# A change to a kernel

A Trainium2 kernel in raw Bass. Each change is traced through the code before it is run; then its result is given, and at the end why.

## The inputs

From the reference program:

~~~python
kernel_name = 'mk_xattn_seq_d4_seqx_r8_57d083'
~~~

The reference program's inputs, by name, type and shape:

~~~text
x: float32 [4, 256, 256]
ctx_2048: float32 [4, 256, 256]
mask_BxS2_bf1: bool [4, 256]
mask_Bx1xSxS2_ff0: float32 [4, 1, 256, 256]
L0_xattn_ln1_scale: float32 [256]
L0_xattn_ln1_offset: float32 [256]
L0_xattn_wq1: float32 [256, 2048]
L0_xattn_bq1: float32 [2048]
L0_xattn_wk1: float32 [256, 2048]
L0_xattn_bk1: float32 [2048]
L0_xattn_wv1: float32 [256, 2048]
L0_xattn_bv1: float32 [2048]
L0_xattn_wo1: float32 [2048, 256]
L0_xattn_bo1: float32 [256]
L0_xattn_bias_k1: float32 [1, 1, 16, 128]
L0_xattn_bias_v1: float32 [1, 1, 16, 128]
L0_xattn_ln2_scale: float32 [256]
L0_xattn_ln2_offset: float32 [256]
L0_xattn_wq2: float32 [256, 2048]
L0_xattn_bq2: float32 [2048]
L0_xattn_wk2: float32 [256, 2048]
L0_xattn_bk2: float32 [2048]
L0_xattn_wv2: float32 [256, 2048]
L0_xattn_bv2: float32 [2048]
L0_xattn_wo2: float32 [2048, 256]
L0_xattn_bo2: float32 [256]
L0_xattn_bias_k2: float32 [1, 1, 16, 128]
L0_xattn_bias_v2: float32 [1, 1, 16, 128]
L0_xattn_ln_mlp_scale: float32 [256]
L0_xattn_ln_mlp_offset: float32 [256]
L0_xattn_w_fc1: float32 [256, 1024]
L0_xattn_b_fc1: float32 [1024]
L0_xattn_w_fc2: float32 [1024, 256]
L0_xattn_b_fc2: float32 [256]
L1_xattn_ln1_w: float32 [256]
L1_xattn_ln1_b: float32 [256]
L1_xattn_ln2_w: float32 [256]
L1_xattn_ln2_b: float32 [256]
L1_xattn_maa_x: float32 [256]
L1_xattn_maa_w1: float32 [256, 160]
L1_xattn_maa_w2: float32 [5, 32, 256]
L1_xattn_maa_stack: float32 [5, 256]
L1_xattn_time_decay: float32 [256]
L1_xattn_decay_w1: float32 [256, 64]
L1_xattn_decay_w2: float32 [64, 256]
L1_xattn_faaaa: float32 [32, 8]
L1_xattn_Wr: float32 [256, 256]
L1_xattn_Wk: float32 [256, 256]
L1_xattn_Wv: float32 [256, 256]
L1_xattn_Wg: float32 [256, 256]
L1_xattn_Wo: float32 [256, 256]
L1_xattn_gn_w: float32 [256]
L1_xattn_gn_b: float32 [256]
L1_xattn_ffn_maa_k: float32 [256]
L1_xattn_ffn_maa_r: float32 [256]
L1_xattn_ffn_Wk: float32 [256, 256]
L1_xattn_ffn_Wr: float32 [256, 256]
L1_xattn_ffn_Wv: float32 [256, 256]
L2_xattn_Wq: float32 [256, 256]
L2_xattn_Wk: float32 [256, 256]
L2_xattn_Wv: float32 [256, 256]
L2_xattn_Wo: float32 [256, 256]
L2_xattn_ln_gamma: float32 [256]
L2_xattn_ln_beta: float32 [256]
L2_xattn_gate: float32 [1]
L3_xattn_Wq: float32 [256, 256]
L3_xattn_bq: float32 [256]
L3_xattn_Wk: float32 [256, 64]
L3_xattn_bk: float32 [64]
L3_xattn_Wv: float32 [256, 64]
L3_xattn_bv: float32 [64]
L3_xattn_Wo: float32 [256, 256]
L3_xattn_bo: float32 [256]
L3_xattn_gamma: float32 [256]
L3_xattn_beta: float32 [256]
~~~

## The kernel

This version passes the check below. Parts that the changes do not touch are left out, as marked.

~~~python
from contextlib import ExitStack
import numpy as np
import concourse.bass as bass
from concourse import mybir
F32 = mybir.dt.float32
F32R = mybir.dt.float32r
U8 = mybir.dt.uint8
ALU = mybir.AluOpType
ACT = mybir.ActivationFunctionType
AX = mybir.AxisListType
P = 128
B, S, D = 4, 256, 256
TOK = B * S
NT = TOK // P
NC = D // P
# ... lines 16 to 19 left out
HALF = TOK // 2
# ... lines 21 to 34 left out
class Chip:
    def __init__(self, nc, stack):
        self.nc = nc
        def sb(name, shape, dt=F32):
            return stack.enter_context(nc.sbuf_tensor(name, shape, dt))
# ... lines 40 to 46 left out
        self.psum = stack.enter_context(nc.psum_tensor("psum", [P, 8, BANK], F32))
# ... lines 48 to 65 left out
class LayerNorm:
    def __init__(self, chip, stack, tag, rows, scale_of, offset_of, eps, hi=None, lo=None, plain=None, bank=0, room=None, moments=None):
        sb = lambda n, s: stack.enter_context(chip.nc.sbuf_tensor(f"{tag}_{n}", s, F32))
        self.tag, self.chip, self.rows, self.scale_of, self.offset_of, self.eps = tag, chip, rows, scale_of, offset_of, float(eps)
        self.hi, self.lo, self.plain, self.bank, self.ready = hi, lo, plain, bank, None
        self.xn, self.full = room if room else (sb("normed", [P, NT, D]), sb("full", [P, 4, BANK]) if hi is not None else None)
# ... lines 72 to 111 left out
    def tensor(self, pe):
        for n in range(4):
            half, c = n // 2, n % 2
# ... lines 115 to 118 left out
    def scalar(self, act):
        for n in range(4):
            half, c = n // 2, n % 2
# ... lines 122 to 130 left out
HT = HALF // P
# ... lines 132 to 140 left out
        at = order.index(behind) + 1
# ... lines 142 to 163 left out
def stage_layer0(chip, d, raw, prefetch):
    nc, ps = chip.nc, chip.psum
# ... lines 166 to 171 left out
    ORDER = layer0_orders()
# ... lines 173 to 179 left out
    with ExitStack() as st:
        sb = lambda n, s, t=F32: st.enter_context(nc.sbuf_tensor(f"a_{n}", s, t))
        sem = lambda n: chip.semaphore(f"a_{n}")
# ... lines 183 to 194 left out
        one = sb("ones", [P, 2])
# ... lines 196 to 201 left out
        bn, mv, ve, rstd = sb("ln_bn", [P, HT, 6]), sb("ln_mean_var", [P, HT, 2]), sb("ln_var_eps", [P, HT]), sb("ln_rstd", [P, HT])
# ... lines 203 to 225 left out
        two = lambda ap: ap.rearrange("p (b s) -> p b s", b=HB)
# ... lines 227 to 238 left out
        with nc.Block() as block:
            @block.sync
            def _(sp):
                def weights(n, j):
# ... lines 243 to 255 left out
                    dst = raw[n][:, :, :]
                    if j == LOOPS and n == 'v':
                        dst = dst.rearrange("p c (f n) -> p (c f) n", n=D)
# ... lines 259 to 363 left out
            def _(pe):
# ... lines 365 to 381 left out
                for i in range(-1, LOOPS + 1):
                    for s in ORDER[i]:
# ... lines 384 to 388 left out
                        if k == 'C':
                            half = i + 1
# ... lines 391 to 480 left out
                        if k == 'G':
# ... lines 482 to 485 left out
                            for j in range(2):
                                b, q = m % 2, j
                                for f in range(NF):
                                    lhs = [u_of(a, c, f)[:, b, q * P:(q + 1) * P] for a, c in ((q_hi, k_hi), (q_lo, k_lo))]
# ... lines 490 to 492 left out
            def _(act):
# ... lines 494 to 502 left out
                for i in range(-1, LOOPS + 1):
                    for s in act_order(ORDER[i]):
# ... lines 505 to 519 left out
                        elif k == 'C':
                            act.wait_ge(acc_full, n + 1)
                            act.activation(ctx_hi[:, m, (i + 1) * HALF:(i + 2) * HALF], acc(n), ACT.Copy).then_inc(acc_hi, 1)
                            if i < 0 and m == 1:
                                query_weights(0)
                        elif k == 'L':
                            e = event_of(i)
                            act.wait_ge(acc_free, n + 1)
                            act.activation(h_hi[:, m, e % 2 * HALF:(e % 2 + 1) * HALF], ln_full[:, m, :], ACT.Copy).then_inc(ln_hi, 1)
# ... lines 529 to 538 left out
                        elif k == 'V':
                            act.wait_ge(acc_full, n + 1)
                            act.activation(v_hi[:, m, :], acc(n), ACT.Copy).then_inc(acc_hi, 1)
# ... lines 542 to 552 left out
            def _(dve):
# ... lines 554 to 559 left out
                def moments_ahead(n, first, last):
# ... lines 561 to 568 left out
                    dve.tensor_scalar(next_ve[:, first:last], next_mv[:, first:last, 1], EPS0, None, ALU.add).then_inc(next_var, 1)
                def columns():
                    dve.wait_ge(vec_turned, 1)
                    dve.tensor_copy(chip.hvecs[:, :], ps[:, 4, 0:NHV]).then_inc(vec_ok, 1)
                    dve.tensor_copy(chip.vecs[:, :, :], ps[:, 2, 0:NC * NV].rearrange("p (c v) -> p c v", c=NC)).then_inc(vec_ok, 1)
# ... lines 574 to 591 left out
                def query_weights(j):
                    dve.wait_ge(q_rounded, j + 1)
                    if j < LOOPS:
                        dve.scalar_tensor_tensor(wlo['q'][:, :, :], raw['q'][:, :, :], C, whi['q'][:, :, :].bitcast(F32), ALU.mult, ALU.subtract).then_inc(split['q'], 1)
# ... lines 596 to 600 left out
                for i in range(-1, LOOPS + 1):
                    e = event_of(i)
                    t0 = e % 2 * HT
                    for s in dve_order(ORDER[i]):
# ... lines 605 to 618 left out
                        elif k == 'X':
# ... lines 620 to 626 left out
                            for j in (2 * m, 2 * m + 1):
                                dve.wait_ge(ln_stat, HT * e + j + 1)
                                dve.bn_aggr(mv[:, j, :], bn[:, j, :]).then_inc(ln_aggr, 1)
                            if m == 1:
                                dve.wait_ge(ln_aggr, HT * (e + 1))
                                dve.tensor_scalar(ve[:, :], mv[:, :, 1], EPS0, None, ALU.add).then_inc(ln_var, 1)
                        elif k == 'Y':
                            dve.wait_ge(ln_rstd, e + 1)
                            for j in (2 * m, 2 * m + 1):
                                dve.tensor_scalar(xn[:, j, :], chip.x[:, t0 + j, :], mv[:, j, 0:1], rstd[:, j:j + 1], ALU.subtract, ALU.mult).then_inc(ln_norm, 1)
                            if i < 0 and m == 1:
                                query_weights(0)
                        elif k == 'L':
# ... lines 640 to 643 left out
                            dve.tensor_scalar(ln_full[:, m, :], acc(n), chip.vec(name + '_scale', m), chip.vec(name + '_offset', m),
                                              ALU.mult, ALU.add).then_inc(acc_free, 1)
                            if m == 1 and e in (0, 5):
                                cols = slice(e % 2 * HALF, (e % 2 + 1) * HALF)
                                dve.wait_ge(ln_hi, 2 * e + 2)
                                dve.tensor_tensor(h_lo[:, 1, cols], ln_full[:, 1, :], h_hi[:, 1, cols].bitcast(F32), ALU.subtract).then_inc(h_ok, 1)
                        elif k == 'C':
                            cols = slice((i + 1) * HALF, (i + 2) * HALF)
# ... lines 652 to 675 left out
                        elif k == 'B':
# ... lines 677 to 686 left out
                        elif k == 'O':
                            rows = slice(half_of(i - 1) * HT + 2 * m, half_of(i - 1) * HT + 2 * m + 2)
                            dve.wait_ge(acc_full, n + 1)
                            dve.tensor_tensor(chip.x[:, rows, :], chip.x[:, rows, :], acc(n).rearrange("p (j n) -> p j n", j=2), ALU.add).then_inc(acc_free, 1)
                        elif k == 'F':
                            j = m + (8 if i == LOOPS else 0)
                            dst = [u_of(a, c, m) for a, c in ((q_hi, k_hi), (q_lo, k_lo))]
                            dve.wait_ge(acc_hi, HI[i, s] + 1)
                            dve.tensor_copy(dst[0], two(u[:, j % UB, :])).then_inc(acc_free, 1)
                            dve.wait_ge(acc_free, n + 1)
                            dve.tensor_tensor(dst[1], two(u[:, j % UB, :]), dst[0].bitcast(F32), ALU.subtract).then_inc(u_ok, 1)
                        elif k == 'G':
                            half = m // 2
                            rows = slice(half * HT + 2 * (m % 2), half * HT + 2 * (m % 2) + 2)
                            dve.wait_ge(acc_full, n + 1)
                            dve.wait_ge(b2_ok, half + 1)
# ... lines 703 to 707 left out
E1 = 256
H1, S1 = 32, 8
KM = 32
NMIX = 5
KD = 64
L1_WEIGHTS = ['Wr', 'Wk', 'Wv', 'Wg', 'Wo', 'ffn_Wk', 'ffn_Wr', 'ffn_Wv']
R1 = S + 1
def layer1_memory(chip, st, d, raw):
    nc = chip.nc
# ... lines 717 to 724 stand in the diff
    def load(sp):
        def go(dst, src):
            sp.dma_start(dst, src).then_inc(ld, 16)
            count[0] += 16
        for b in range(B):
# ... lines 730 to 738 stand in the diff
    return m, load
def stage_layer1(chip, m, xe, kT, vT, rT, wT, gT, make_ln, prefetch, ld_ctx):
    nc, ps = chip.nc, chip.psum
    w = m['w']
    HP = P // S1
    with ExitStack() as st:
        sb = lambda n, s, t=F32: st.enter_context(nc.sbuf_tensor(f"mix_{n}", s, t))
# ... lines 746 to 752 stand in the diff
        th = sb("th", [P, 2, BANK])
        same = sb("same_head", [P, P])
        dmask = sb("d_mask", [P, S1])
        spread = sb("spread", [P, S1, P], F32R)
        gather = sb("gather", [P, S1, P])
        centre = sb("centre", [P, P])
        v_hi, v_lo = sb("v_hi", [P, NC, B, R1 + 1], F32R), sb("v_lo", [P, NC, B, R1 + 1], F32R)
        state = sb("state", [P, 2, NC, B, S])
        epsc, one = sb("eps", [P, 1]), sb("one", [P, 1])
        next_stat, next_aggr, next_var = sem("next_stats"), sem("next_aggr"), sem("next_var_ok")
        cur = lambda c: xe[:, c, :, 1:R1]
        flat = lambda ap: ap.rearrange("p b s -> p (b s)")
        batches = lambda ap: ap.rearrange("p (b s) -> p b s", s=S)
# ... lines 766 to 785 stand in the diff
        (mats, dmask_ok, spread_ok, gather_ok, gather_low, centre_ok, ones_ok, th_more, gate_ok, mats_zero, v_hi_ok, v_lo_ok, uk_ok, ruk_ok, v_full, kv_ok, s0_ok, st_ok, z_ok, g_full, ru_full, ru_v, att_ok,
         sq_ok, var_full, log_ok, rstd_ok, gn_ok, gated, o_full, ru_read, x_ok) = (
            sem(n) for n in ("mats", "dmask_ok", "spread_ok", "gather_ok", "gather_low", "centre_ok", "ones_ok", "th_more", "gate_ok", "first_zero", "v_hi_ok", "v_lo_ok", "uk_ok", "ruk_ok", "v_full", "kv_ok", "s0_ok",
                             "states_ok", "z_ok", "gathered", "ru_full", "ru_v", "gn_read", "squared", "var_full",
                             "log_ok", "rstd_ok", "normed", "gated", "out_full", "ru_read", "x_ok"))
# ... lines 791 to 793 left out
        room = (mixed[:, 1].rearrange("p c (t n) -> p (c t) n", n=D), None)
        ln1, ln = make_ln(1)(st, bank=4, room=room, moments=chip.moments('x')), make_ln(2)(st, bank=4, room=room)
        ln.ready = (x_ok, 0)
        ch = lambda n: (n // 2, n % 2)
        half = lambda n: slice((n % 2) * HALF, (n % 2 + 1) * HALF)
        bh = lambda n: slice(2 * (n % 2), 2 * (n % 2) + 2)
        kv_of = lambda c: ps[:, 2 * c:2 * c + 2, :].rearrange("p h n -> p (h n)")
        cm_first, cm_shifted, cm_mixed, k_full, relu_ok, kk_ok, r_full, tanh_ok, o2_full, t_ok = (
            chip.semaphore(f"cm_{n}") for n in ("first", "shifted", "mixed", "k_full", "relu_ok", "kk_ok", "r_full", "tanh_ok", "v_full", "t_ok"))
        sx2, xr = wT, first
        xk = rT[:, :, :].rearrange("p c (b s) -> p c b s", s=S)
# ... lines 805 to 807 left out
        two = lambda q: slice(2 * q, 2 * q + 2)
        def channel_mix_vector(dve):
            def mix(dst, name, h):
                for c in range(NC):
                    dve.wait_ge(cm_shifted, 2 * h + c + 1)
                    dve.scalar_tensor_tensor(dst[:, c, two(h), :], sx2[:, c, two(h), :], chip.vec(name, c), xe[:, c, two(h), 1:R1], ALU.mult, ALU.add).then_inc(cm_mixed, 1)
            def square(c, h):
                dve.wait_ge(relu_ok, 2 * h + c + 1)
                n = 2 * c + h
                dve.scalar_tensor_tensor(kk[:, c, half(n)], ps[:, n, :], 0.0, kk[:, c, half(n)], ALU.max, ALU.mult).then_inc(kk_ok, 1)
# ... lines 818 to 829 left out
            for q in range(4):
                dve.wait_ge(o2_full, q + 1)
                dve.wait_ge(tanh_ok, q + 1)
                dve.scalar_tensor_tensor(gated_v[:, two(q), :], tanh_r[:, two(q), :], 1.0, ps[:, 2 * (q % 2) + q // 2, :].rearrange("p (j n) -> p j n", j=2), ALU.add, ALU.mult).then_inc(t_ok, 1)
                dve.wait_ge(t_ok, q + 1)
                dve.scalar_tensor_tensor(chip.x[:, two(q), :], gated_v[:, two(q), :], 0.5, chip.x[:, two(q), :], ALU.mult, ALU.add)
        def channel_mix_scalar(act):
            for h in range(2):
                for c in range(NC):
                    n = 2 * c + h
                    act.wait_ge(k_full, 2 * h + c + 1)
                    act.activation(kk[:, c, half(n)], ps[:, n, :], ACT.Relu).then_inc(relu_ok, 1)
                for q in (2 * h, 2 * h + 1):
                    act.wait_ge(r_full, q + 1)
                    act.activation(tanh_r[:, two(q), :], ps[:, 4 + q, :].rearrange("p (j n) -> p j n", j=2), ACT.Tanh, scale=0.5).then_inc(tanh_ok, 1)
        def channel_mix_tensor(pe):
            for h in range(2):
                pe.wait_ge(cm_mixed, 4 * h + 2)
                for c in range(NC):
                    n = 2 * c + h
                    for k in range(NC):
                        mm = pe.matmul(ps[:, n, :], w['ffn_Wk'][:, k, c * P:(c + 1) * P], flat(xk[:, k, two(h), :]), start=k == 0, stop=k == NC - 1)
# ... lines 852 to 854 left out
                for t in range(4 * h, 4 * h + 4):
                    for k in range(NC):
                        mm = pe.matmul(ps[:, 4 + t // 2, (t % 2) * D:(t % 2 + 1) * D], xr[:, k, t // 2, (t % 2) * P:(t % 2 + 1) * P], w['ffn_Wr'][:, k, :], start=k == 0, stop=k == NC - 1)
                    if t % 2:
                        mm.then_inc(r_full, 1)
            for t in range(NT):
# ... lines 861 to 863 left out
                for k in range(NC):
                    mm = pe.matmul(ps[:, 2 * (q % 2) + q // 2, (t % 2) * D:(t % 2 + 1) * D], kk[:, k, t * P:(t + 1) * P], w['ffn_Wv'][:, k, :], start=k == 0, stop=k == NC - 1)
                if t % 2:
                    mm.then_inc(o2_full, 1)
        with nc.Block() as block:
            block.sync(prefetch)
            @block.tensor
            def _(pe):
                def begin(key):
                    n, bank = num[key], bank_of(key)
                    prior = [i for i in range(n) if bank_of(uses[i][:2]) == bank]
                    if prior:
                        pe.wait_ge(act_free if uses[prior[-1]][2] == 'act' else dve_free, nth(prior[-1]))
                    return ps[:, bank, :]
                def product(key, weight, cols, src, rows=P):
                    out = begin(key)[0:rows, :]
                    for c in range(NC):
                        mm = pe.matmul(out, weight[:, c, cols], src(c), start=c == 0, stop=c == NC - 1)
                    mm.then_inc(full, 1)
                def spread_values(e, c):
                    if c == 0:
                        pe.wait_ge(spread_ok, e + 1)
                    if e == 0:
                        pe.wait_ge(v_lo_ok, c + 1)
# ... lines 888 to 894 stand in the diff
                        out = batches(ps[:, n, :])
                        pe.matmul(out, spread[:, e, :], v_hi[:, c, bh(n), 0:S], start=True, stop=False)
                        pe.matmul(out, spread[:, e, :], v_lo[:, c, bh(n), 0:S], start=False, stop=True).then_inc(v_full, 1)
                ln1.tensor(pe)
                for key in issue:
# ... lines 900 to 938 stand in the diff
                            pe.wait_ge(mix_dve, i + 1)
                            pe.wait_ge(mix_pool, i + 1)
                        product(key, w['W' + what[1]], slice((n // 2) * P, (n // 2 + 1) * P), lambda c: mixed[:, i % 3, c, half(n)])
                def gather_outputs(g, cs):
                    for c in cs:
                        pe.wait_ge(z_ok, NC * g + c + 1)
                        for n in (2 * c, 2 * c + 1):
                            mm = pe.matmul(ps[:, 4 + n, :], gather[:, g, :], z[g % 2][:, c, half(n)], start=g == 0, stop=g == S1 - 1)
                            if g == S1 - 1:
                                mm.then_inc(g_full, 1)
                    if g < S1 - 1 and 1 in cs:
                        mm.then_inc(g_full, 1)
                def gather_bonus(n):
                    if n == 0:
# ... lines 953 to 968 stand in the diff
                        gather_outputs(e - LATE, range(NC))
                    if e >= 5:
                        gather_bonus(e - 5)
                gather_bonus(3)
                gather_outputs(S1 - 2, range(NC))
                gather_outputs(S1 - 1, range(NC))
                for n in range(4):
                    pe.wait_ge(sq_ok, n + 1)
                    pe.matmul(ps[:, n, :], same[:, :], sq[:, n // 2, half(n)], start=True, stop=True).then_inc(var_full, 1)
                for t in range(NT):
# ... lines 979 to 983 left out
                    for c in range(NC):
                        mm = pe.matmul(ps[:, t // 2, (t % 2) * D:(t % 2 + 1) * D], z[0][:, c, t * P:(t + 1) * P], w['Wo'][:, c, :], start=c == 0, stop=c == NC - 1)
# ... lines 986 to 990 left out
            def _(dve):
                for h in range(2):
                    ln1.normalise(dve, h)
                dve.tensor_copy(xe[:, :, :, 0:1], chip.vecs[:, :, PREV + B:PREV + 2 * B].unsqueeze(3)).then_inc(shifted, 1)
                dve.wait_ge(shifted, 1)
                for h in range(2):
# ... lines 997 to 999 left out
                    for c in range(NC):
                        dve.wait_ge(shifted, NC * h + c + 2)
                        dve.scalar_tensor_tensor(first[:, c, two(h), :], sx[:, c, two(h), :], chip.vec('L1_xattn_maa_x', c), xe[:, c, two(h), 1:R1], ALU.mult, ALU.add).then_inc(first_ok, 1)
# ... lines 1003 to 1005 left out
                for e in range(S1):
                    dve.tensor_scalar(spread[:, e, :], same[:, :], dmask[:, e:e + 1], None, ALU.mult).then_inc(spread_ok, 1)
                dve.scalar_tensor_tensor(centre[:, :], same[:, :], -1.0 / S1, chip.ident[:, :], ALU.mult, ALU.add).then_inc(centre_ok, 1)
                for e in range(S1):
                    dve.tensor_scalar(gather[:, e, :], same[:, :], -1.0 / S1, None, ALU.mult).then_inc(gather_low, 1)
                for e in range(S1):
                    dve.wait_ge(gather_low, e + 1)
                    dve.tensor_scalar(gather[:, e, e:P:S1], same[:, e:P:S1], 1.0 - 1.0 / S1, None, ALU.mult).then_inc(gather_ok, 1)
                def scale(i, x, n):
                    c, h = ch(n)
                    dve.wait_ge(full, made['m' + x, n])
                    dve.scalar_tensor_tensor(batches(scaled[:, i % 2, c, half(n)]), batches(ps[:, bank_of(('m' + x, n)), :]),
                                             chip.vec('L1_xattn_maa_stack', c, MIX[x]), sx[:, c, bh(n), :], ALU.add, ALU.mult).then_inc(dve_free, 1)
                def values_low(c):
                    dve.wait_ge(v_hi_ok, c + 1)
                    dve.tensor_tensor(v_lo[:, c, :, 0:R1], vT[:, c, :, :], v_hi[:, c, :, 0:R1].bitcast(F32), ALU.subtract).then_inc(v_lo_ok, 1)
                for i, x in enumerate(ORDER):
# ... lines 1023 to 1040 stand in the diff
                        dve.tensor_tensor_scan(flat(state[:, e % 2, c, :, :]), flat(wT[:, c, :, :]), kv_of(c), 0.0, ALU.mult, ALU.add).then_inc(st_ok, 1)
                        if (e, c) == LAST:
                            dve.wait_ge(g_full, S1 - 2)
                            dve.wait_ge(st_ok, S1 * NC)
                            dve.wait_ge(z_ok, S1 * NC - 1)
                            dve.tensor_tensor(z[e % 2][:, c, :], rT[:, c, :], flat(state[:, e % 2, c, :, :]), ALU.mult).then_inc(z_ok, 1)
                def norm(i):
                    n = SEQ[i]
                    dve.wait_ge(rstd_ok, i + 1)
                    dve.scalar_tensor_tensor(att[:, n // 2, half(n)], ps[:, 4 + n, :], chip.vec('L1_xattn_gn_w', n // 2), sq[:, n // 2, half(n)], ALU.mult, ALU.mult).then_inc(gn_ok, 1)
                def gate(i):
# ... lines 1052 to 1054 left out
                    dve.scalar_tensor_tensor(z[0][:, n // 2, half(n)], att[:, n // 2, half(n)], chip.vec('L1_xattn_gn_b', n // 2), gT[:, n // 2, half(n)],
                                             ALU.add, ALU.mult).then_inc(gated, 1)
# ... lines 1057 to 1070 left out
                dve.tensor_copy(xe[:, :, :, 0:1], chip.vecs[:, :, PREV:PREV + B].unsqueeze(3)).then_inc(cm_first, 1)
                for q in range(4):
                    dve.wait_ge(o_full, q + 1)
                    dve.scalar_tensor_tensor(chip.x[:, 2 * q:2 * q + 2, :], ps[:, q, :].rearrange("p (j n) -> p j n", j=2), 0.5,
                                             chip.x[:, 2 * q:2 * q + 2, :], ALU.mult, ALU.add).then_inc(x_ok, 1)
# ... lines 1076 to 1081 left out
            def _(pool):
# ... lines 1083 to 1086 left out
                pool.memset(same[:, :], 1.0).then_inc(mats, 1)
                v = same[:, :].rearrange("p (h e) -> p h e", e=S1)
                pool.wait_ge(mats, 1)
                pool.affine_select(out=v, in_=v, compare_op=ALU.is_ge, fill=0.0, base=0, pattern=[[-S1, HP], [0, S1]], channel_multiplier=1).then_inc(mats, 1)
                pool.wait_ge(mats, 2)
                pool.affine_select(out=v, in_=v, compare_op=ALU.is_ge, fill=0.0, base=S1 - 1, pattern=[[S1, HP], [0, S1]], channel_multiplier=-1).then_inc(mats, 1)
                for i, x in enumerate(ORDER):
                    pool.wait_ge(dve_free, nth(num[('m' + x, 3)]))
# ... lines 1095 to 1101 stand in the diff
                    for c in range(NC):
                        if (e, c) == LAST:
# ... lines 1104 to 1113 stand in the diff
                            pool.wait_ge(act_free, nth(num['pg', n]))
                            pool.tensor_tensor(gT[:, n // 2, half(n)], tanh_of(n), gT[:, n // 2, half(n)], ALU.mult).then_inc(gate_ok, 1)
                    if e in (3, 4):
                        c = e - 3
                        pool.wait_ge(ru_read, 4)
                        pool.tensor_tensor(batches(att[:, c, :]), batches(ru[:, c, :]), vT[:, c, :, 1:R1], ALU.mult).then_inc(ru_v, 1)
# ... lines 1120 to 1124 left out
            def _(act):
                def first_states(e, c):
                    act.wait_ge(v_full, 4 * e + 2 * c + 2)
                    act.activation(batches(kv_of(c))[:, :, 0:1], m['s0'][:, c, :, e:e + 1], ACT.Copy).then_inc(s0_ok, 1)
                ln1.scalar(act)
                act.wait_ge(ones_ok, 1)
# ... lines 1131 to 1141 stand in the diff
                        act.activation(tanh_of(n), src, ACT.Tanh, scale=0.5).then_inc(th_ok, 1)
                        act.activation(gT[:, c, half(n)], src, ACT.Copy).then_inc(act_free, 1)
# ... lines 1144 to 1159 stand in the diff
                        act.activation(wT[:, c, bh(n), 1:S], batches(e1[:, n % 2, :])[:, :, 0:S - 1], ACT.Exp, scale=-1.0).then_inc(e_ok, 1)
                        act.wait_ge(e_ok, n + 1)
                    elif what in ('pk', 'pv'):
                        act.activation((kT if what == 'pk' else vT)[:, c, bh(n), 1:R1], batches(src), ACT.Copy).then_inc(act_free, 1)
                        if what == 'pv' and h == 1:
                            act.wait_ge(act_free, nth(i))
                            act.wait_ge(mats_zero, 3)
                            act.activation(v_hi[:, c, :, 0:R1], vT[:, c, :, :], ACT.Copy).then_inc(v_hi_ok, 1)
                    elif what == 'pr':
# ... lines 1169 to 1181 stand in the diff
                for i, n in enumerate(SEQ):
                    act.wait_ge(var_full, n + 1)
                    act.activation(sq[:, n // 2, half(n)], ps[:, n, :], ACT.Ln, scale=1.0 / S1, bias=epsc[:, :]).then_inc(log_ok, 1)
                for i, n in enumerate(SEQ):
                    act.wait_ge(log_ok, i + 1)
                    act.activation(sq[:, n // 2, half(n)], sq[:, n // 2, half(n)], ACT.Exp, scale=-0.5).then_inc(rstd_ok, 1)
# ... lines 1188 to 1200 left out
N2, N3 = B * SMALL[2].H, B * SMALL[3].H
# ... lines 1202 to 1217 left out
def last_layers_orders():
# ... lines 1219 to 1222 left out
    def put(at, pieces, step=1):
# ... lines 1224 to 1250 left out
    bank, earlier, held, ring = {}, {}, {}, 0
# ... lines 1252 to 1261 left out
    maxima, at = 0, -1
# ... lines 1263 to 1267 left out
    for kind, p in pe:
# ... lines 1269 to 1277 left out
        if kind == 'F':
# ... lines 1279 to 1282 left out
            if evictor(p) == 'dve':
# ... lines 1284 to 1290 left out
                if p[:2] == ('OP', 3):
                    dve.append(('moments', p[2]))
                    if p[2] == B - 1:
# ... lines 1294 to 1304 left out
def layers_2_and_3(chip, d, out):
    nc, ps = chip.nc, chip.psum
    pe_order, act_order, dve_order, bank_of, earlier, behind = last_layers_orders()
# ... lines 1308 to 1315 left out
    with ExitStack() as st:
        sb = lambda n, s, t=F32: st.enter_context(nc.sbuf_tensor(n, s, t))
        sem = lambda n: chip.semaphore(f"t_{n}")
# ... lines 1319 to 1327 left out
        ring = sb("sums", [P, 2, 8, S])
# ... lines 1329 to 1331 left out
        bn, mv, ve, rstd = sb("fin_bn", [P, NT, 6]), sb("fin_mean_var", [P, NT, 2]), sb("fin_var_eps", [P, NT]), sb("fin_rstd", [P, NT])
# ... lines 1333 to 1340 left out
        flat = lambda ap, t, k: ap.rearrange("p (t h e) -> p t h e", t=t, h=k)
# ... lines 1342 to 1346 left out
        f_full, act_free, dve_free, hi_ok = sem("piece_full"), sem("piece_read_act"), sem("piece_read_dve"), sem("hi_ok")
# ... lines 1348 to 1366 left out
        def made(eng, p):
            eng.wait_ge(f_full, number[p] + 1)
        R = ROWS.index('L3_xattn_gamma')
        def normed(eng, b, u):
            j = 2 * b + u
            eng.wait_ge(rstd_ok, b + 1)
            eng.tensor_scalar(y[:, b % 2, u, :], chip.x[:, j, :], mv[:, j, 0:1], rstd[:, j:j + 1], ALU.subtract, ALU.mult).then_inc(y_ok, 1)
        def scale_norm(eng, b):
            eng.wait_ge(y_ok, 2 * b + 2)
            eng.tensor_tensor(y[:, b % 2, :, :], y[:, b % 2, :, :], chip.rows[:, R:R + 1, :].to_broadcast([P, 2, D]), ALU.mult).then_inc(z_ok, 1)
# ... lines 1377 to 1379 left out
        with nc.Block() as block:
# ... lines 1381 to 1541 left out
            def _(act):
                def evict(p):
# ... lines 1544 to 1557 left out
                    else:
                        _, l, h, c = p
                        r = P if kind == 'Q' else SMALL[l].KR
                        dst = (q_hi if kind == 'Q' else k_hi)[0:r, c, :]
# ... lines 1562 to 1779 left out
def build(nc, d, out):
    with ExitStack() as stack:
        chip = Chip(nc, stack)
        with ExitStack() as l01:
            raw = {n: l01.enter_context(nc.sbuf_tensor(f"w{n}_raw", [P, QUAD, D] if n == 'o' else [P, NC, BANK], F32)) for n in 'qkvo'}
# ... lines 1785 to 1791 left out
            with ExitStack() as l1:
# ... lines 1793 to 1798 left out
                with ExitStack() as seq:
                    sq = lambda n, s: seq.enter_context(nc.sbuf_tensor(n, s, F32))
                    kT, vT = sq("k_T", [P, NC, B, R1]), sq("v_T", [P, NC, B, R1])
                    wT = sq("w_T", [P, NC, B, S])
                    rT, gT = sq("r_T", [P, NC, TOK]), sq("g_T", [P, NC, TOK])
# ... lines 1804 to 1830 left out
~~~

## The check

Each version is built for the chip and then run in the instruction-level simulator with its race detector on. The run must end, and the outputs must be finite and agree with the reference within bounds. A version can fail by a data race, a semaphore race, a deadlock, NaN or inf, wrong values, a read of memory that it has not written, or a refusal by the build. The simulator fills memory that was never written with NaN and refuses most reads of bytes that still belong to an earlier tile.

## Change 1, to the kernel above

~~~diff
--- before.py
+++ after.py
@@ -717,8 +717,8 @@
     sb = lambda n, s: st.enter_context(nc.sbuf_tensor(f"r_{n}", s, F32))
     place = [raw[n][:, :, i * E1:(i + 1) * E1] for n in 'qkv' for i in range(2)] + [raw['o'][:, 2 * i:2 * i + 2, :] for i in range(2)]
     w = dict(zip(L1_WEIGHTS, place))
-    m = {'w': w, 'maa_w1': sb("maa_w1", [P, NC, NMIX * KM]), 'maa_w2': sb("maa_w2", [P, E1]), 'maa_w2e': sb("maa_w2e", [KM, E1]),
-         'decay_w1': sb("decay_w1", [P, NC, KD]), 'decay_w2': sb("decay_w2", [KD, E1]),
+    m = {'w': w, 'maa_w1': sb("maa_w1", [P, NC, NMIX * KM]), 'maa_w2': sb("maa_w2", [P, E1]), 'maa_w2e': sb("maa_w2e", [P, E1]),
+         'decay_w1': sb("decay_w1", [P, NC, KD]), 'decay_w2': sb("decay_w2", [P, E1]),
          's0': sb("s0", [P, NC, B, S1]), 'ld': chip.semaphore("ld_layer1")}
     ld = m['ld']
     count = [0]
@@ -730,9 +730,11 @@
             go(m['s0'][:, :, b, :], d['ctx_2048'][b, 2:2 + S1, :].rearrange("r (q e) -> (r q) e", e=S1).rearrange("(c p) e -> p c e", p=P))
         go(m['maa_w1'][:, :, :], d['L1_xattn_maa_w1'].rearrange("(c p) n -> p c n", p=P))
         go(m['maa_w2'][:, :], d['L1_xattn_maa_w2'][0:4].rearrange("i k n -> (i k) n"))
-        go(m['maa_w2e'][:, :], d['L1_xattn_maa_w2'][4])
+        for b in range(B):
+            go(m['maa_w2e'][KM * b:KM * b + KM, :], d['L1_xattn_maa_w2'][4])
         go(m['decay_w1'][:, :, :], d['L1_xattn_decay_w1'].rearrange("(c p) n -> p c n", p=P))
-        go(m['decay_w2'][:, :], d['L1_xattn_decay_w2'])
+        for h in range(2):
+            go(m['decay_w2'][KD * h:KD * h + KD, :], d['L1_xattn_decay_w2'])
         for n in L1_WEIGHTS:
             go(w[n][:, :, :], d[f'L1_xattn_{n}_T'].rearrange("(c p) n -> p c n", p=P))
         sp.wait_ge(ld, count[0])
@@ -746,7 +748,7 @@
         sem = lambda n: chip.semaphore(f"mix_{n}")
         sx = sb("shift", [P, NC, B, S])
         first = sb("first", [P, NC, B, S])
-        lowA, lowB = sb("lowA", [P, TOK]), sb("lowB", [KM, TOK])
+        lowA, lowB = sb("lowA", [P, TOK]), sb("lowB", [P, S])
         scaled = sb("scaled", [P, 2, NC, TOK])
         mixed = sb("mixed", [P, 3, NC, TOK])
         e1 = sb("e1", [P, 2, BANK])
@@ -766,20 +768,22 @@
         ruk, ru = first, mixed[:, 0]
         z = [mixed[:, 2], sx[:, :, :, :].rearrange("p c b s -> p c (b s)")]
         att, sq = scaled[:, 0], scaled[:, 1]
-        dec = flat(first[0:KD, 0, :, :])
+        dec = flat(first[:, 0, 0:2, :])
         tanh_of = lambda n: (th if n < 2 else e1)[:, n % 2, :]
         MIX = {'w': 1, 'k': 0, 'v': 2, 'r': 3, 'g': 4}
         ORDER = 'wkvrg'
-        BANKS = {'low': (0, 1), 'mw': (4, 5, 6, 7), 'mk': (0, 1, 2, 3), 'logate': (4, 5), 'd1': (6, 7), 'mv': (4, 5, 0, 1), 'mr': (2, 3, 6, 7),
-                 'pk': (4, 5, 0, 1), 'd2': (2, 3, 6, 7), 'mg': (0, 1, 4, 5), 'pv': (6, 7, 2, 3), 'pr': (4, 5, 6, 7), 'pg': (4, 5, 6, 7)}
-        uses = [(what, n, 'dve' if what[0] == 'm' else 'act') for what in BANKS for n in range(len(BANKS[what]))]
+        BANKS = {'low': (0, 1), 'mw': (4, 5, 6, 7), 'mk': (0, 1, 2, 3), 'logate': (4,), 'd1': (6,), 'mv': (4, 5, 0, 1), 'mr': (2, 3, 6, 7),
+                 'pk': (4, 5, 0, 1), 'd2': (2, 3, 6, 7), 'pv': (4, 5, 6, 7), 'mg': (0, 1, 2, 3), 'pr': (4, 5, 6, 7), 'pg': (4, 5, 6, 7)}
+        PLAN = ['low', 'mw', 'mk', 'logate', 'd1', 'mv', 'mr', 'pk01', 'd201', 'pk23', 'd223', 'pv01', 'mg', 'pv23', 'pr', 'pg']
+        uses = [(p[:2] if p[2:].isdigit() else p, int(n)) for p in PLAN for n in (p[2:] if p[2:].isdigit() else range(len(BANKS[p])))]
+        uses = [(what, n, 'dve' if what[0] == 'm' else 'act') for what, n in uses]
         num = {u[:2]: i for i, u in enumerate(uses)}
         bank_of = lambda key: BANKS[key[0]][key[1]]
         turn = {'mw': 'mk', 'mv': 'mr'}
         issue = [key for u in uses if u[0] not in turn.values() for key in [u[:2]] + ([(turn[u[0]], u[1])] if u[0] in turn else [])]
         made = {key: i + 1 for i, key in enumerate(issue)}
         nth = lambda i: sum(u[2] == uses[i][2] for u in uses[:i + 1])
-        last_read = lambda i: made[('d1', 1) if ORDER[i - 3] == 'w' else ('p' + ORDER[i - 3], 3)]
+        last_read = lambda i: made[('d1', 0) if ORDER[i - 3] == 'w' else ('p' + ORDER[i - 3], 3)]
         full, act_free, dve_free, shifted, first_ok, low_ok, mix_dve, mix_pool, dec_ok, e_ok, th_ok = (
             sem(n) for n in ("full", "act_read", "dve_read", "shifted", "first_ok", "low_ok", "mixed_dve",
                              "mixed_pool", "dec_ok", "e_ok", "th_ok"))
@@ -888,7 +892,7 @@
                         if c == 0:
                             pe.wait_ge(dve_free, nth(num['mg', 1]))
                         else:
-                            pe.wait_ge(act_free, nth(num['pv', 3]))
+                            pe.wait_ge(dve_free, nth(num['mg', 3]))
                     else:
                         pe.wait_ge(st_ok, (e - 1) * NC + c + 1)
                     for n in (2 * c, 2 * c + 1):
@@ -900,39 +904,50 @@
                     what, n = key
                     if key == ('mw', 0):
                         pe.wait_ge(ln1.turned_out, 4)
-                    if key == ('pr', 0):
-                        spread_values(0, 0)
-                        spread_values(0, 1)
-                    if key == ('pg', 0):
-                        spread_values(1, 0)
-                    if key == ('pg', 2):
-                        spread_values(1, 1)
-                    if what in ('low', 'logate'):
+                    for e, c, ahead in ((0, 0, ('pr', 0)), (0, 1, ('pr', 2)), (1, 0, ('pg', 0)), (1, 1, ('pg', 2)), (2, 0, ('pg', 3))):
+                        if key == ahead:
+                            spread_values(e, c)
+                    if what == 'low':
                         pe.wait_ge(first_ok, NC * n + NC)
-                        src = lambda c: flat(first[:, c, bh(n), :])
-                        if what == 'low':
-                            product(key, m['maa_w1'], slice(0, P), src)
-                        else:
-                            product(key, m['maa_w1'], slice(P, NMIX * KM), src, KM)
+                        product(key, m['maa_w1'], slice(0, P), lambda c: flat(first[:, c, bh(n), :]))
+                    elif what == 'logate':
+                        out = begin(key)
+                        for c in range(NC):
+                            for b in range(B):
+                                mm = pe.matmul(out[KM * b:KM * b + KM, 0:S], m['maa_w1'][:, c, P:NMIX * KM], first[:, c, b, :],
+                                               start=c == 0, stop=c == NC - 1, tile_position=(0, KM * b))
+                        mm.then_inc(full, 1)
+                    elif what == 'mg':
+                        if n == 0:
+                            pe.wait_ge(low_ok, 4)
+                            out = [begin((what, k)) for k in range(4)]
+                            for c, b in ((1, 0), (1, 2), (0, 1), (0, 3)):
+                                pe.matmul(out[2 * c + b // 2][:, b % 2 * S:(b % 2 + 1) * S], m['maa_w2e'][KM * b:KM * b + KM, c * P:(c + 1) * P],
+                                          lowB[KM * b:KM * b + KM, :], start=True, stop=True, tile_position=(KM * b, 0))
+                            for c, b in ((0, 0), (0, 2), (1, 1), (1, 3)):
+                                pe.matmul(out[2 * c + b // 2][:, b % 2 * S:(b % 2 + 1) * S], m['maa_w2e'][KM * b:KM * b + KM, c * P:(c + 1) * P],
+                                          lowB[KM * b:KM * b + KM, :], start=True, stop=True, tile_position=(KM * b, 0)).then_inc(full, 1)
                     elif what[0] == 'm':
                         i, (c, _h) = MIX[what[1]], ch(n)
-                        pe.wait_ge(low_ok, 4 if i == 4 else 2)
+                        pe.wait_ge(low_ok, 2)
                         out = begin(key)
-                        if i < 4:
-                            lhs, rhs = m['maa_w2'][KM * i:KM * i + KM, c * P:(c + 1) * P], lowA[KM * i:KM * i + KM, half(n)]
-                        else:
-                            lhs, rhs = m['maa_w2e'][:, c * P:(c + 1) * P], lowB[:, half(n)]
-                        tile = (KM * i, 0) if i < 4 else (0, 0)
-                        pe.matmul(out, lhs, rhs, start=True, stop=True, tile_position=tile).then_inc(full, 1)
+                        pe.matmul(out, m['maa_w2'][KM * i:KM * i + KM, c * P:(c + 1) * P], lowA[KM * i:KM * i + KM, half(n)],
+                                  start=True, stop=True, tile_position=(KM * i, 0)).then_inc(full, 1)
                     elif what == 'd1':
-                        if n == 0:
-                            pe.wait_ge(mix_dve, 1)
-                            pe.wait_ge(mix_pool, 1)
-                        product(key, m['decay_w1'], slice(0, KD), lambda c: mixed[:, 0, c, half(n)], KD)
+                        pe.wait_ge(mix_dve, 1)
+                        pe.wait_ge(mix_pool, 1)
+                        out = begin(key)
+                        for c in range(NC):
+                            for k in range(4):
+                                mm = pe.matmul(out[KM * k:KM * k + KM, :], m['decay_w1'][:, c, k % 2 * KM:k % 2 * KM + KM], mixed[:, 0, c, half(k // 2)],
+                                               start=c == 0, stop=c == NC - 1, tile_position=(0, KM * k))
+                        mm.then_inc(full, 1)
                     elif what == 'd2':
+                        c, h = ch(n)
                         pe.wait_ge(dec_ok, 2)
                         out = begin(key)
-                        pe.matmul(out, m['decay_w2'][:, (n // 2) * P:(n // 2 + 1) * P], dec[:, half(n)], start=True, stop=True).then_inc(full, 1)
+                        pe.matmul(out, m['decay_w2'][KD * h:KD * h + KD, c * P:(c + 1) * P], dec[KD * h:KD * h + KD, :], start=True, stop=True,
+                                  tile_position=(KD * h, 0)).then_inc(full, 1)
                     else:
                         i = ORDER.index(what[1])
                         if n == 0:
@@ -953,16 +968,17 @@
                         pe.wait_ge(centre_ok, 1)
                     pe.wait_ge(ru_v, n // 2 + 1)
                     pe.matmul(ps[:, 4 + n, :], centre[:, :], att[:, n // 2, half(n)], start=False, stop=False)
+                pe.wait_ge(ruk_ok, NC)
+                pe.wait_ge(act_free, nth(num['pg', 3]))
+                for n in range(4):
+                    pe.matmul(ps[:, 4 + n, :], same[:, :], flat(ruk[:, n // 2, bh(n), :]), start=True, stop=True).then_inc(ru_full, 1)
                 for e in range(2, S1):
-                    spread_values(e, 0)
+                    if e > 2:
+                        spread_values(e, 0)
                     if e == S1 - 1:
                         gather_outputs(e - LATE, range(NC))
                     spread_values(e, 1)
                     if e == 2:
-                        pe.wait_ge(ruk_ok, NC)
-                        pe.wait_ge(act_free, nth(num['pg', 3]))
-                        for n in range(4):
-                            pe.matmul(ps[:, 4 + n, :], same[:, :], flat(ruk[:, n // 2, bh(n), :]), start=True, stop=True).then_inc(ru_full, 1)
                         pe.wait_ge(gather_ok, S1)
                         pe.wait_ge(ru_read, 4)
                     if e < S1 - 1:
@@ -1023,18 +1039,20 @@
                     if i >= 2:
                         dve.wait_ge(mix_pool, i - 1)
                     for n in range(4):
+                        if x == 'g' and n == 2:
+                            values_low(0)
                         scale(i, x, n)
                     dve.wait_ge(dve_free, nth(num[('m' + x, 3)]))
                     if i >= 3:
                         dve.wait_ge(full, last_read(i))
                     dve.tensor_tensor(batches(mixed[:, i % 3, 0, :]), batches(scaled[:, i % 2, 0, :]), cur(0), ALU.add).then_inc(mix_dve, 1)
-                for c in range(NC):
-                    values_low(c)
                 for e in range(S1):
                     for c in range(NC):
                         dve.wait_ge(s0_ok, e * NC + c + 1)
                         later = batches(kv_of(c))[:, :, 1:S]
                         dve.tensor_tensor(later, kT[:, c, :, 1:S], later, ALU.mult).then_inc(kv_ok, 1)
+                        if (e, c) == (0, 0):
+                            values_low(1)
                         dve.wait_ge(kv_ok, e * NC + c + 1)
                         if e >= 2:
                             dve.wait_ge(z_ok, (e - 2) * NC + c + 1)
@@ -1095,7 +1113,10 @@
                     if i >= 3:
                         pool.wait_ge(full, last_read(i))
                     pool.tensor_tensor(batches(mixed[:, i % 3, 1, :]), batches(scaled[:, i % 2, 1, :]), cur(1), ALU.add).then_inc(mix_pool, 1)
-                pool.wait_ge(act_free, nth(num['pr', 3]))
+                for c in range(NC):
+                    pool.wait_ge(uk_ok, c + 1)
+                    pool.wait_ge(act_free, nth(num['pr', 2 * c + 1]))
+                    pool.tensor_tensor(flat(ruk[:, c, :, :]), rT[:, c, :], flat(ruk[:, c, :, :]), ALU.mult).then_inc(ruk_ok, 1)
                 for e in range(S1):
                     if e >= 2:
                         pool.wait_ge(g_full, e - 1)
@@ -1104,10 +1125,6 @@
                             continue
                         pool.wait_ge(st_ok, e * NC + c + 1)
                         pool.tensor_tensor(z[e % 2][:, c, :], rT[:, c, :], flat(state[:, e % 2, c, :, :]), ALU.mult).then_inc(z_ok, 1)
-                    if e == 0:
-                        for c in range(NC):
-                            pool.wait_ge(uk_ok, c + 1)
-                            pool.tensor_tensor(flat(ruk[:, c, :, :]), rT[:, c, :], flat(ruk[:, c, :, :]), ALU.mult).then_inc(ruk_ok, 1)
                     if e in (2, 5):
                         for n in (0, 1) if e == 2 else (2, 3):
                             pool.wait_ge(th_more, n + 1)
@@ -1131,11 +1148,9 @@
                 for i, (what, n, reader) in enumerate(uses):
                     c, h = ch(n)
                     src = ps[:, bank_of((what, n)), :]
-                    if what == 'pr' and n == 0:
-                        first_states(0, 0)
-                        first_states(0, 1)
-                    if what == 'pg' and n % 2 == 0:
-                        first_states(1, n // 2)
+                    for e, k, ahead in ((0, 0, ('pr', 0)), (0, 1, ('pr', 2)), (1, 0, ('pg', 0)), (1, 1, ('pg', 2)), (2, 0, ('pg', 3))):
+                        if (what, n) == ahead:
+                            first_states(e, k)
                     if reader == 'act':
                         act.wait_ge(full, made[what, n])
                     if what == 'pg':
@@ -1144,16 +1159,15 @@
                         act.wait_ge(th_ok, n + 1)
                         act.activation(tanh_of(n), tanh_of(n), ACT.Identity, bias=one[:, :]).then_inc(th_more, 1)
                     elif what in ('low', 'logate'):
-                        dst, src = (lowA[:, half(n)], src) if what == 'low' else (lowB[:, half(n)], src[0:KM, :])
+                        dst, src = (lowA[:, half(n)], src) if what == 'low' else (lowB[:, :], src[:, 0:S])
                         act.activation(dst, src, ACT.Tanh).then_inc(act_free, 1)
-                        if n == 1:
+                        if (what, n) != ('low', 0):
                             act.wait_ge(act_free, nth(i))
                             act.sem_inc(low_ok, 2)
                     elif what == 'd1':
-                        act.activation(dec[:, half(n)], src[0:KD, :], ACT.Tanh).then_inc(act_free, 1)
-                        if n == 1:
-                            act.wait_ge(act_free, nth(i))
-                            act.sem_inc(dec_ok, 2)
+                        act.activation(dec, src, ACT.Tanh).then_inc(act_free, 1)
+                        act.wait_ge(act_free, nth(i))
+                        act.sem_inc(dec_ok, 2)
                     elif what == 'd2':
                         act.activation(e1[:, n % 2, :], src, ACT.Exp, bias=chip.vec('L1_xattn_time_decay', c)).then_inc(act_free, 1)
                         act.wait_ge(act_free, nth(i))
@@ -1169,13 +1183,13 @@
                         act.activation(rT[:, c, half(n)], src, ACT.Copy).then_inc(act_free, 1)
                         if h == 1:
                             act.activation(ruk[:, c, :, :], kT[:, c, :, 1:R1], ACT.Identity, scale=chip.vec('L1_xattn_faaaa', c)).then_inc(uk_ok, 1)
+                for n in range(4):
+                    act.wait_ge(ru_full, n + 1)
+                    act.activation(ru[:, n // 2, half(n)], ps[:, 4 + n, :], ACT.Copy).then_inc(ru_read, 1)
                 for e in range(2, S1):
                     for c in range(NC):
-                        first_states(e, c)
-                    if e == 2:
-                        for n in range(4):
-                            act.wait_ge(ru_full, n + 1)
-                            act.activation(ru[:, n // 2, half(n)], ps[:, 4 + n, :], ACT.Copy).then_inc(ru_read, 1)
+                        if (e, c) != (2, 0):
+                            first_states(e, c)
                 for n in range(4):
                     act.wait_ge(g_full, S1 + n)
                     act.activation(sq[:, n // 2, half(n)], ps[:, 4 + n, :], ACT.Square).then_inc(sq_ok, 1)
~~~

### Trace

1. The hunks, in order.
- Memory: `maa_w2e` and `decay_w2` grow to P partitions. The loads repeat them at 32-row and 64-row offsets.
- `lowB` becomes [P, S]. `dec` becomes `first[:, 0, 0:2]` over all partitions.
- `BANKS`, `PLAN` and `uses`: `logate` and `d1` have one piece each. pk, d2 and pv are split, and mg moves to banks 0-3. `last_read` names `('d1', 0)`.
- `spread_values(0, 1)` waits on mg3 instead of pv3.
- PE: new placing of the spreads, tiled logate, mg, d1 and d2.
- PE: the bonus product (`same` x `ruk`) moves before the e loop.
- DVE: `values_low` calls move. Pool: `ruk` moves ahead of the z products.
- ACT: `first_states`, `low_ok`, `dec_ok` and the `ru` copies move.

2. Loads. `maa_w2e` rows 0, 32, 64 and 96 each get `[4]`, a [32, 256] block. `decay_w2` rows 0 and 64 get [64, 256]. `go` adds 16 to `count[0]` each time, and `sp.wait_ge(ld, count[0])` follows that total. All 128 partitions are written. Fewer-partition tensors already reserved those bytes on every partition, and `lowB` shrinks from 4096 to 1024 bytes, so space does not grow.

3. Parsing `PLAN`. `'pk01'[2:]` is digits and gives pk0, pk1. `'d201'` gives d2 0, 1, and `'d1'[2:]` is empty, so its range is 1. Order: low 0-1; mw; mk; logate (bank 4); d1 (6); mv (4,5,0,1); mr (2,3,6,7); pk0-1 (4,5); d2 0-1 (2,3); pk2-3 (0,1); d2 2-3 (6,7); pv0-1 (4,5); mg (0-3); pv2-3 (6,7); pr (4-7); pg (4-7). `issue` only interleaves mk with mw and mr with mv. `begin` waits on the latest earlier user of each bank: mv0 on logate, mr2 on d1, mg0 on pk2, mg2 on d2 0, pr2 on pv2. Each of those is evicted earlier in its reader's order.

4. logate. Four outputs lie in quadrants 0, 32, 64 and 96 of bank 4, columns 0:256. The c loop is outside the b loop, so four groups are open at once. Does one start clear another? The Trainium skill's PSUM page makes the zero region bank x quadrants written, so they are independent. ACT reads `src[:, 0:S]`, all written. The dropped `first_ok` wait is covered because PE already waited for 4 at low 1. `low_ok` gains 2 at low 1 and 2 at logate, reaching the 4 that mg wants.

5. d1. k = 0, 1 hold decay columns 0:32 and 32:64 for half 0 in partitions 0:64; k = 2, 3 hold the same for half 1 in 64:128. d2 with h = n % 2 reads `dec[KD*h:...]` with weight rows `KD*h`, so half and partitions agree. `wait_ge(dec_ok, 2)` follows the completed tanh. Writing `dec` over `first` comes after `full` for d1, later on PE than every low and logate read. ACT writes `ruk` over `first` only after waiting `full` for all d2.

6. mg values. Batch b sits at rows 32b, and its output is bank 2c + b//2, columns b%2*256. That is the layout `scale` reads. Every bank gets both halves. Increments come from (0,0), (0,2), (1,1), (1,3), finishing banks 0, 1, 2, 3 in that order. With `made` growing by one per mg key, the counts match. The n = 1..3 keys issue nothing, and all four `begin` waits stand before the first matmul.

7. Do two row tiles collide in one bank? (0,1) uses rows 32:64 into bank 0, columns 256:512; two matmuls later (0,0) uses rows 0:32 into bank 0, columns 0:256. No semaphore stands between them. The skill's PSUM page says different row tiles must not access one bank at once and that software must keep them apart. (0,0) can start once (1,0) leaves row tile 0, while (0,1) is still draining. On the chip this is a real exposure. The two write disjoint bytes, each bank gets one start per half with no accumulation, and the values survive in issue order. Whether the race detector models overlap inside TensorE is not shown by any printed line. This stays open.

8. Spread and first-state order.
- pr0: PE waits `v_lo_ok` 1. DVE gives it before `scale` of mg2, from `v_hi_ok` 1, which ACT gives at pv1. pv1 is issued and evicted before mg, so there is no cycle.
- pr2: `v_lo_ok` 2 needs DVE past (0,0), which needs `s0_ok` 1. ACT produces that ahead of evicting pr0, on `v_full` 2. `v_hi_ok` 2 came at pv3. It closes.
- pg0 needs `st_ok` 1, pg2 needs 2, and pg3 needs 3. The third scan is (1,0), fed by ACT at pg0 on `v_full` 6. ACT at pg3 waits 4*2+0+2 = 10, and PE has issued 4+4+2 = 10.

9. Banks for the spreads. c = 0 writes banks 0, 1 after `dve_free` of mg1; c = 1 writes banks 2, 3 after mg3. The old pv3 bank-3 use is gone, so mg3 is the right last reader.

10. Pool. `ruk` c = 0 waits `uk_ok` 1 and pr1, and c = 1 waits pr3. The removed pr3 wait is thus still met before any z product. z[0] is `mixed[:, 2]`, last read by pv3; `st_ok` 1 descends from spread(0,0), issued after pv3.

11. Bonus. PE waits `ruk_ok` 2 and the pg3 eviction before writing banks 4-7. ACT reaches its `ru` copies after pg3 and then (2,1), which needs `v_full` 12 from a spread issued after the bonus. PE waits `ru_read` 4 before gathers. `ru` is `mixed[:, 0]`, last read by pr. DVE (2,0) needs `s0_ok` 5 and `z_ok` 1; Pool gives the latter without waiting on PE. There is no cycle.

12. Mixed slots. r into slot 0 waits made d1; g into slot 1 waits pk3; both are the last readers. `wT` is complete before `s0_ok` 1, because ACT waits `e_ok` n+1 at each d2. For pk into `kT`, the pv3 wait on `act_free` covers it.

13. Weighing. Numbering, counts, layouts and orders all close. The riskiest new access is mg's pair of row tiles in one bank. The matmul page says matmuls start and end in program order, which orders their writes but does not rule out overlap. Should a fault appear, it would be that bank conflict. With values right and all cross-engine edges closed, a pass is slightly more likely.

Verdict before the run: it passes the check (chance of passing: 60 in 100).

### Result

The version failed with a data race.

~~~text
PsumBankConflict: PSUM bank conflict (core 0): PE WRITE(psum) and the earlier PE WRITE(psum) both use PSUM bank 0, partitions 0-31, and nothing orders them: the earlier instruction is PE instruction #4459 and engine PE is only synchronized with PE instructions through #4450. PSUM collision: two Tensor Engine matmuls from different row tiles (stationary operands at SBUF partitions 32 and 0, tiling mode 32x128) write the same PSUM bank quadrant (partitions 0-127 and 0-127) without ordering. The PE array runs different row tiles of one tiling mode concurrently; on trn2 this is NRT error 1004 (PSUM_COLLISION) at 4 or more fp32 columns per matmul and silently wrong sums at 1-2 columns.
Prior Instruction I-9853 :  PE Matmult out=[dt.float32@psum_set+256:[[4096, 128], [1, 256]]] in=[dt.float32@mix_lowB_set+8192:[[256, 32], [1, 256]], dt.float32@r_maa_w2e_set+8192:[[256, 32], [1, 128]]] start_tensor_calc=True stop_tensor_calc=True tile_size=(32, 128) tile_position=(32, 0) 
Current Instruction I-9855 :  PE Matmult out=[dt.float32@psum_set:[[4096, 128], [1, 256]]] in=[dt.float32@mix_lowB_set:[[256, 32], [1, 256]], dt.float32@r_maa_w2e_set:[[256, 32], [1, 128]]] start_tensor_calc=True stop_tensor_calc=True tile_size=(32, 128) tile_position=(0, 0)  update:S[mix_full]++1
~~~

## Trying a fix

Step 7 found it: #4459 is batch 0 of c = 0, row tile 0; the earlier write is batch 1, row tile 32, both in bank 0. Banks 1, 2 and 3 repeat the pattern. PE must wait for the first four matmuls' completion before the second four.

~~~diff
--- before.py
+++ after.py
@@ -785,4 +785,5 @@
         nth = lambda i: sum(u[2] == uses[i][2] for u in uses[:i + 1])
         last_read = lambda i: made[('d1', 0) if ORDER[i - 3] == 'w' else ('p' + ORDER[i - 3], 3)]
+        mg_first = sem("mg_first")
         full, act_free, dve_free, shifted, first_ok, low_ok, mix_dve, mix_pool, dec_ok, e_ok, th_ok = (
             sem(n) for n in ("full", "act_read", "dve_read", "shifted", "first_ok", "low_ok", "mixed_dve",
@@ -924,5 +925,6 @@
                             for c, b in ((1, 0), (1, 2), (0, 1), (0, 3)):
                                 pe.matmul(out[2 * c + b // 2][:, b % 2 * S:(b % 2 + 1) * S], m['maa_w2e'][KM * b:KM * b + KM, c * P:(c + 1) * P],
-                                          lowB[KM * b:KM * b + KM, :], start=True, stop=True, tile_position=(KM * b, 0))
+                                          lowB[KM * b:KM * b + KM, :], start=True, stop=True, tile_position=(KM * b, 0)).then_inc(mg_first, 1)
+                            pe.wait_ge(mg_first, 4)
                             for c, b in ((0, 0), (0, 2), (1, 1), (1, 3)):
                                 pe.matmul(out[2 * c + b // 2][:, b % 2 * S:(b % 2 + 1) * S], m['maa_w2e'][KM * b:KM * b + KM, c * P:(c + 1) * P],
~~~

Each matmul of the first loop adds one to `mg_first`, and PE waits for all four, so both row tiles of banks 0 to 3 are ordered. Only PE touches this semaphore, its producers precede the wait, and `full` keeps its four mg counts, so no deadlock or shifted count arises. The remaining risks are one more semaphore and a second fault in the later reordered spreads, bonus or `ruk` that the first message hid. A pass is likely. Chance of passing: 82 in 100.

The patched version passed the check.

The run confirms that `pe.wait_ge(mg_first, 4)` cures the conflict in all four banks; the patched version was not run on a chip. It gives up overlap between the loops: (0,0) needs only (0,1) finished, yet also waits for (0,3). The cause's "#4459 is batch 0 of c = 0" is false: the message gives that number to the earlier instruction, batch 1 on row tile 32.

## Why change 1 failed

The deciding rule is on the Trainium skill's PSUM page and in the message: different row tiles may not write one bank at the same time, and software must order them. The page measured error 1004 at 4 or more fp32 columns; here there are 256, so a chip is exposed too. Before the change each mg piece was one matmul from row tile 0 into its own bank, so mg never put two row tiles into one bank, and `begin` only had to wait for older readers.

The trace in hindsight. Step 7 had the exact pair and the right rule, then left it open because "Whether the race detector models overlap inside TensorE is not shown by any printed line". The rule names two TensorE writes, so the missing wait was enough for a verdict. Step 7 also held that "the values survive in issue order"; the skill page says that matmul writes land in issue order, but it reports an error for two row tiles in one bank at this width. The step followed one bank, though all four have such a pair.

Step 13 then ranked a pass above an unclosed hazard. Its remark that program order "does not rule out overlap" was correct and pointed to failure. The bank order in step 3 and the mg layout in step 6, on which the fault rests, hold against the printed lines.

To carry over. When a change splits a product over row tiles, list row tile and PSUM bank for each matmul; two different row tiles of one tiling mode writing one bank quadrant need a wait or an explicit drain between them or separate banks, even when their columns are disjoint.
